# A change to a kernel

A Trainium2 kernel in Tile for eight cores. Each change is traced through the code before it is run; then its result is given, and at the end why.

## The inputs

From the reference program:

~~~python
kernel_name = 'mk_adj_resnorm_d2_adj_r2_12ec9a'
~~~

The reference program's inputs, by name, type and shape, before any split over the cores:

~~~text
x: bfloat16 [4096, 128]
adj: bfloat16 [4096, 4096]
L0_gnn_gcn_w: bfloat16 [128, 128]
L0_gnn_gcn_b: bfloat16 [128]
L0_gnn_ln_g: bfloat16 [128]
L0_gnn_ln_b: bfloat16 [128]
L0_gnn_w_in: bfloat16 [128, 512]
L0_gnn_conv_w: bfloat16 [256, 4]
L0_gnn_conv_b: bfloat16 [256]
L0_gnn_w_xp: bfloat16 [256, 40]
L0_gnn_w_dt: bfloat16 [8, 256]
L0_gnn_b_dt: bfloat16 [256]
L0_gnn_A_log: bfloat16 [256, 16]
L0_gnn_D_skip: bfloat16 [256]
L0_gnn_w_out: bfloat16 [256, 128]
L1_gnn_x2: bfloat16 [4096, 128]
L1_gnn_eps1: bfloat16 [1]
L1_gnn_eps2: bfloat16 [1]
L1_gnn_W1: bfloat16 [3, 128, 128]
L1_gnn_b1: bfloat16 [3, 128]
L1_gnn_W2: bfloat16 [3, 128, 128]
L1_gnn_b2: bfloat16 [3, 128]
L1_gnn_Wm: bfloat16 [128, 256]
L1_gnn_bm: bfloat16 [128]
~~~

## The kernel

This version passes the check below.

~~~python
import numpy as np
from concourse import bass, mybir
dt = mybir.dt
BF, F32 = dt.bfloat16, dt.float32
ACT = mybir.ActivationFunctionType
OP = mybir.AluOpType
G = [list(range(8))]
NCH = 4
def input_shard_spec():
    return {}
def replay(streams, order):
    code = {"p": "PE", "a": "ACT", "d": "DVE", "g": "POOL"}
    for g in streams.values():
        next(g)
    for item in order.split():
        try:
            streams[item[:-1]].send(code[item[-1]])
        except StopIteration:
            pass
ORDER = """
t0p t0p e0d t0p e0a e0d t0p hp e0a hd f0p f0p f0p f0p vd f0p f0p f0p sd f0p up sd f0a ud ca f0p sd f0a up cd
f0p sd cg ua f0a ud f0a f0d f0p t1p f0d f0a t1p e1a f0a e1d t1p f0a f0d e1a t1p f0p e1a f1p f0d f1p f1p f0a f1p
f0a f0d f1p f0p f1p f0a f1p f1p f0d t2p f1a f0g t2p e2a f1p f1a e2a t2p xd B0g B0d P0p e2a P0d f1p B0g M0p M0p
f1a P0p t2p B0g B0d B0d f1a P0a z0p f1d e2a P0p S0d B0g f1p P0a f2p f2p z0d f1a O0g M0p H0a f1a f2p P0p z0a f2p
f1a B0g f2p P0a f2p f2p f1a S0d P0p z0a f2p P0a O0p z0a f1d P0p H0a O0g M0p S0d P0a f1p P0p f1a O0p S0d M0p O0g
H0a f1a P0a f1a f1d M0p wd H0a P0p f2d O0p O0g z0d P0a f1p z0d f1a t3p S0d P0p e3a f2p O0p f1d M0p H0a f2a f3p
O0d P0a f1g f2p f2a P0p O0g f2a t3p P0a f2d P1p e3a S0d B1g O0p t3p P1a P0p B1g B1d t3p e3a P1p M0p B1g O0d H0a
O0p P1a e3d f2p P0a B1g P1p f2a P0p S0d wp P1a f3p f3p f2a f3p P0a f3p O0g P1p H0a f2a S0d f3p P1a f3p M1p f2a
f3p wa B1d P1p M1p H0a O0p O0g S1d P1a yp f3a P1p B1g f3p yp P1a S1d M1p f3a O1g H1a P1p yp P1a f2d S1d M1p H1a
B1g P1p f3p O1p P1a yp S1d O1g f3a M1p H1a P1p f3a f2p P1a S1d yp H1a f2a P1p M1p f2a f3d O1p O1g P1a M1p yp
f2a f2d S1d f2p H1a P1p f2a O0p O1p O1g P1a O1p f3p f2d O1a O1g O0a H1a S1d O0g P1p f2g f3a O1p O1g M1p P1a wp
yp wa g0d O1p O1g B2d P2p H1a f3a wp yp P2a wd B2g f3a O1p P2p yp f3a B2g S1d P2a M2p g0p yp B2g P2p S2d g0a
H1a M2p P2a yp B2g P2p f3d H2a M2p B2d P2a g0p f3p O2g B2d P2p f3a yp S2d P2a O1g yp f3a P2p f3a O2p S2d yp O2g
P2a O1p H2a M2p O1a P2p g0d B2g H2a S2d M2p f3a O2p P2a f3p yp f3a O2g g0d P2p H2a M2p f3d P2a yp O1g wd g0a
P2p f3g z2p S2d O2p O2g P2a z1p z1a P2p z2a O2p g0d B3g P3p B3d M2p P2a P3a m0d B3g P2p S2d H2a P2a P3p P3a B3g
P2p S2d m1a P3p P2a M2p g0g m1p g0g H2a O2a z2a S2d M3p H2a P3a B3g z2a P3p S3d m1a M3p H2a P3a B3g m0p z1a m0d
P3p H3a z1a M3p B3g O3d m0p O2d P3a O3p m0d z1a O2p P3p S3d B3g z2a m1p P3a m1a O2g P3p S3d H3a M3p P3a m1p m1a
O3g P3p z2d O2p H3a M3p P3a O2d m0p z2d z3p O2p z1d O2g P3p S3d z3a O3p z3a O3g z3a O2p S3d P3a M3p z3a P3p z1g
O2a O3p H3a z3d P3a M3p O2g O3g g1d P3p S3d g1p P3a z3g O3p g1a P3p g2d O3a M3p O3d P3a S3d g2p O3p O3g g1p g2a
O3p g2p S3d O3g g2d m0d O3p O3d ap g2d g1d g2a O3p g1d ap O3a g2d O3g g1a g2g ap g2g g1d g3d ap g1g g1g g3p g3a
g3p g3d g3d ap g3a ap g3d ap g3g ap g3g ap ap ap ap ap ap ap ap n0d n1a n0p n1p n0d n1a n0p n1p n0d n1a n0p n1p
n0d n1a q0p q0p q1p q1p q0d q1d q0a q1a q0a q1a q0d q1d q0g q1g
"""
def op(eng, cost=None, deps=(), out=(), acq=(), rel=(), chain=True, pen=None):
    if isinstance(eng, str):
        eng = [(eng, cost)]
    if isinstance(out, str):
        out = [(out, 0.0)]
    one = lambda v: (v,) if isinstance(v, str) else tuple(v)
    d = {"eng": eng, "deps": one(deps), "out": [(o, 0.0) if isinstance(o, str) else o for o in out],
         "acq": one(acq), "rel": one(rel), "chain": chain}
    if pen:
        d["pen"] = pen
    return d
def mm(cols, count=1):
    return (cols, count)
def ac(n, ptr=0, sb=0):
    return 0.051 + n / 1200 + 0.042 * sb + 0.093 * ptr
def dv(n, rate=1, ptr=0):
    return (62 + n / rate) / 960 + 0.06 * ptr
def kernel(tc, ins, outs):
    nc = tc.nc
    out = outs[0][:, :]
    ins = {n: t[tuple(slice(None) for _ in t.shape)] for n, t in ins.items()}
    V, S, P, T, Y = nc.vector, nc.scalar, nc.gpsimd, nc.tensor, nc.sync
    tabn = np.ones((8, 128, 1), np.float32)
    tabn[0] = 0.0
    table = nc.inline_tensor(tabn)
    with (
        tc.sbuf_pool(name="cst", bufs=1) as cst,
        tc.sbuf_pool(name="big", bufs=1) as big,
        tc.sbuf_pool(name="rot", bufs=2) as rot,
        tc.psum_pool(name="pw", bufs=3) as pw,
        tc.psum_pool(name="pe", bufs=2) as pe,
        tc.psum_pool(name="pb", bufs=2) as pb_,
        tc.psum_pool(name="py", bufs=1) as py_,
    ):
        def psw(shape=(128, 512), dtype=F32):
            return pw.tile(list(shape), dtype, tag="w", name="w")
        def rt_(shape, dtype, tag, bufs=4):
            return rot.tile(list(shape), dtype, tag=tag, name=tag, bufs=bufs)
        rcv = [big.tile([128, 8, 96], BF, name=f"rcv{k}") for k in range(NCH)]
        yr = [big.tile([128, 8, 32], BF, name=f"yr{k}") for k in range(NCH)]
        x1all = [big.tile([128, 8, 128], BF, name=f"x1all{k}") for k in range(NCH)]
        fin = [big.tile([128, 8, 256], BF, name=f"fin{i}") for i in range(2)]
        xh = [big.tile([128, 8, 256], BF, name=f"xh{i}") for i in range(2)]
        shared = [t[:] for t in xh + rcv + yr + x1all + fin]
        with tc.collective(replica_groups=G, shared_outs=shared, sems=16) as cc:
            sem = list(cc.sems)
            def send(o, i, rearrange=None, repeat=None):
                s = sem.pop()
                inc = cc.remote_dma_broadcast_einops(o, i, remote_sem=s, rearrange=rearrange, repeat=repeat)
                cc.wait_inc(s, inc, acquire=[o])
            S.preload_act_table_set("natural_log_exp_and_others")
            ones = cst.tile([128, 128], BF, name="ones")
            V.memset(ones[:], 1.0)
            wrm = rt_([128, 512], BF, "hs", 5)
            V.memset(wrm[:], 1.0)
            ident = cst.tile([128, 128], BF, name="ident")
            P.affine_select(out=ident[:], in_=ones[:], pattern=[[1, 128]], compare_op=OP.is_equal,
                            fill=0.0, base=0, channel_multiplier=-1)
            pid = Y.partition_id()
            adjr = [big.tile([128, 4096], BF, name=f"adjr{k}", tag="A", bufs=4) for k in range(NCH)]
            adjh = big.tile([12, 4096], BF, name="adjh")
            def ld(name, shape, src, eng, dtype=BF, **kw):
                t = cst.tile(list(shape), dtype, name=name)
                eng.dma_start(out=t[:], in_=src, **kw)
                return t
            row = lambda n: ins[n].rearrange("(o k) -> o k", o=1)
            col = lambda n: ins[n].rearrange("(p o) -> p o", o=1)
            xsh = rt_([128, 4, 128], BF, "bT", 5)
            Y.dma_start(out=xsh[:], in_=ins["x"].rearrange("(c b p) d -> c b p d", c=8, p=128)[bass.ds(pid, 1), :, :, :].rearrange("o b p d -> (o p) b d"))
            gcn_w = ld("gcn_w", [128, 128], ins["L0_gnn_gcn_w"][:, :], S)
            for i in range(4):
                Y.dma_start(out=adjr[0][:, 1024 * i:1024 * i + 1024], in_=ins["adj"][bass.ds(pid * 128, 128), 1024 * i:1024 * i + 1024])
            w_in = ld("w_in", [128, 512], ins["L0_gnn_w_in"][:, :], S)
            Y.dma_start(out=adjh[0:3, :], in_=ins["adj"][bass.ds((pid * 128 + 4093) % 4096, 3), :])
            _ = [
                Y.dma_start(out=adjh[3 * k:3 * k + 3, :], in_=ins["adj"][bass.ds(pid * 128 + 1024 * k - 3, 3), :]) for k in range(1, NCH)]
            pv = cst.tile([128, 16], BF, name="pv")
            Y.dma_start(out=pv[:, 0:1], in_=col("L0_gnn_gcn_b"))
            Y.dma_start(out=pv[:, 1:2], in_=col("L0_gnn_ln_g"))
            Y.dma_start(out=pv[:, 2:3], in_=col("L0_gnn_ln_b"))
            mk = ld("mk", [128, 1], table[bass.ds(pid, 1), :, :].rearrange("o p k -> (o p) k"), Y, dtype=F32)
            w_xp = ld("w_xp", [128, 2, 40], ins["L0_gnn_w_xp"].rearrange("(h p) k -> p h k", p=128), Y)
            w_dt = ld("w_dt", [8, 256], ins["L0_gnn_w_dt"][:, :], Y)
            convwb = ld("convwb", [128, 256, 4], ins["L0_gnn_conv_w"].partition_broadcast(128), Y)
            convb = ld("convb", [1, 256], row("L0_gnn_conv_b"), Y)
            brow = cst.tile([1, 288], BF, name="brow")
            V.memset(brow[:, 256:288], 0.0)
            Y.dma_start(out=brow[:, 0:256], in_=row("L0_gnn_b_dt"))
            alog = ld("alog", [32, 16], ins["L0_gnn_A_log"].rearrange("(s c) n -> s c n", s=8)[bass.ds(pid, 1), :, :].rearrange("o c n -> (o c) n"), Y)
            warm = psw()
            for i in range(7):
                T.matmul(warm[:, 0:512], lhsT=ones[:], rhs=wrm[:], start=True, stop=True)
            px_ = psw([128, 4, 128], BF)
            for b in range(4):
                T.transpose(px_[:, b, :], xsh[:, b, :], ident[:])
            xT = rt_([128, 4, 128], BF, "hc", 5)
            V.tensor_copy(out=xT[:], in_=px_[:])
            pw_ = psw([128, 4, 128])
            for b in range(4):
                T.matmul(pw_[:, b, :], lhsT=xT[:, b, :], rhs=gcn_w[:], start=True, stop=True)
            for i in range(2):
                xw = rt_([128, 2, 128], BF, "hc", 5)
                V.tensor_copy(out=xw[:], in_=pw_[:, 2 * i:2 * i + 2, :])
                send(xh[i][:], xw[:].rearrange("p b d -> p (b d)"), repeat="R p f -> S p R f")
            P.memset(adjr[1][:, 0:2], 0.0)
            for k in range(1, NCH):
                Y.dma_start(out=adjr[k][:], in_=ins["adj"][bass.ds(pid * 128 + 1024 * k, 128), :])
            Dbc = ld("Dbc", [128, 256], ins["L0_gnn_D_skip"].partition_broadcast(128), Y)
            w_out = ld("w_out", [128, 2, 128], ins["L0_gnn_w_out"].rearrange("(h p) k -> p h k", p=128), Y)
            xown = ld("xown", [128, NCH, 128], ins["x"].rearrange("(k r) d -> k r d", k=NCH)[:, bass.ds(pid * 128, 128), :].rearrange("k p d -> p k d"), Y)
            bmb = ld("bmb", [128, 128], ins["L1_gnn_bm"].partition_broadcast(128), Y)
            W1 = ld("W1", [128, 3, 128], ins["L1_gnn_W1"].rearrange("l e d -> e l d"), Y)
            W2 = ld("W2", [128, 3, 128], ins["L1_gnn_W2"].rearrange("l e d -> e l d"), Y)
            Wm = ld("Wm", [128, 256], ins["L1_gnn_Wm"][:, :], Y)
            pv2 = cst.tile([128, 8], BF, name="pv2")
            for i in range(3):
                Y.dma_start(out=pv2[:, 2 + i:3 + i], in_=ins["L1_gnn_b1"][i, :].rearrange("(p o) -> p o", o=1))
                Y.dma_start(out=pv2[:, 5 + i:6 + i], in_=ins["L1_gnn_b2"][i, :].rearrange("(p o) -> p o", o=1))
            Y.dma_start(out=pv2[:, 0:1], in_=ins["L1_gnn_eps1"].partition_broadcast(128))
            Y.dma_start(out=pv2[:, 1:2], in_=ins["L1_gnn_eps2"].partition_broadcast(128))
            cen = cst.tile([128, 128], BF, name="cen")
            V.tensor_scalar(out=cen[:], in0=ident[:], scalar1=-1.0 / 128, scalar2=None, op0=OP.add)
            onesm = cst.tile([128, 128], BF, name="onesm")
            V.memset(onesm[:], 1.0 / 128)
            onef = cst.tile([128, 1], F32, name="onef")
            V.memset(onef[:], 1.0)
            c40 = cst.tile([128, 1], F32, name="c40")
            V.memset(c40[:], 40.0)
            epsb = cst.tile([128, 1], F32, name="epsb")
            V.memset(epsb[:], 1e-5)
            sel0 = cst.tile([128, 8], BF, name="sel0")
            sel = cst.tile([128, 8], BF, name="sel")
            P.affine_select(out=sel0[:], in_=ones[:, 0:8], pattern=[[-16, 8]], compare_op=OP.is_ge,
                            fill=0.0, base=0, channel_multiplier=1)
            P.affine_select(out=sel[:], in_=sel0[:], pattern=[[16, 8]], compare_op=OP.is_ge,
                            fill=0.0, base=15, channel_multiplier=-1)
            pvf = cst.tile([128, 3], F32, name="pvf")
            wc = cst.tile([128, 4, 256], BF, name="wc")
            negA = cst.tile([32, 16], F32, name="negA")
            selA = cst.tile([96, 4, 8, 16], BF, name="selA")
            V.memset(selA[:], 0.0)
            selC = cst.tile([96, 8, 16], BF, name="selC")
            P.affine_select(out=selC[:], in_=ones[0:96, :].rearrange("p (c n) -> p c n", c=8), pattern=[[0, 8], [-1, 16]],
                            compare_op=OP.is_equal, fill=0.0, base=-80, channel_multiplier=1)
            W288 = cst.tile([128, 2, 288], BF, name="W288")
            adjT = big.tile([128, 32, NCH, 132], BF, name="adjT")
            uT = [big.tile([128, 256], BF, name=f"uT{k}") for k in range(NCH)]
            duT = [big.tile([128, 256], BF, name=f"duT{k}") for k in range(NCH)]
            szT = [big.tile([128, 256], BF, name=f"szT{k}") for k in range(NCH)]
            res = [big.tile([128, 128], F32, name=f"res{k}") for k in range(NCH)]
            resP = [big.tile([128, 2, 128], F32, name=f"resP{q}") for q in range(2)]
            hTs = [big.tile([128, 131], BF, name=f"hT{k}") for k in range(NCH)]
            def both(o, i, e):
                if e == "DVE":
                    V.tensor_copy(out=o, in_=i)
                else:
                    S.activation(out=o, in_=i, func=ACT.Copy)
            EV = lambda n: [("ACT", ac(n)), ("DVE", dv(n))]
            def transposes(k):
                ps = {}
                def tp():
                    for g in range(4):
                        yield op("PE", mm(1024), deps=f"adj{k}{g}" if k == 0 else f"adj{k}", acq="w", out=f"tp{k}{g}", chain=False)
                        ps[g] = psw([128, 8, 128], BF)
                        for j in range(8):
                            b = g * 8 + j
                            T.transpose(ps[g][:, j, :], adjr[k][:, b * 128:(b + 1) * 128], ident[:])
                def ev():
                    for g in range(4):
                        e = yield op(EV(1024), deps=f"tp{k}{g}", rel="w", out=f"adjT{k}{g}", chain=False, pen=(0, (0.8)))
                        both(adjT[:, g * 8:(g + 1) * 8, k, 4:132], ps[g][:], e)
                return tp(), ev()
            def setup0():
                yield op("DVE", 0.08, deps="pv", out="pvf")
                V.tensor_copy(out=pvf[:], in_=pv[:, 0:3])
            def setup3():
                yield op("ACT", 0.11, deps="alog")
                S.activation(out=negA[:], in_=alog[:], func=ACT.Exp)
                yield op("DVE", 0.08)
                V.tensor_scalar(out=negA[:], in0=negA[:], scalar1=-1.0, scalar2=None, op0=OP.mult)
                yield op("POOL", 0.78, out="selA")
                P.affine_select(out=selA[0:32].rearrange("p g c n -> p (g c) n"), in_=negA[:].unsqueeze(1).to_broadcast([32, 32, 16]),
                                pattern=[[-1, 32], [0, 16]], compare_op=OP.is_equal, fill=0.0, base=0, channel_multiplier=1)
            def setup():
                for k in range(4):
                    yield op("DVE", 0.34, deps="convw", out=f"wc{k}")
                    V.tensor_tensor(out=wc[:, k, :], in0=w_in[:, 0:256], in1=convwb[:, :, k], op=OP.mult)
            def setup2():
                wxT = cst.tile([8, 2, 128], BF, name="wxT")
                yield op("PE", mm(256), deps="wxp", acq="w")
                ps = psw([8, 2, 128], BF)
                for h in range(2):
                    T.transpose(ps[:, h, :], w_xp[:, h, 0:8], ident[:])
                e = yield op(EV(256), rel="w")
                both(wxT[:], ps[:], e)
                yield op("PE", mm(512), acq="w")
                ps = psw([128, 2, 256])
                for h in range(2):
                    T.matmul(ps[:, h, :], lhsT=wxT[:, h, :], rhs=w_dt[:], start=True, stop=True)
                e = yield op(EV(512), rel="w")
                both(W288[:, :, 0:256], ps[:], e)
                yield op("DVE", 0.1, out="W288")
                V.tensor_copy(out=W288[:, :, 256:288], in_=w_xp[:, :, 8:40])
            def halos():
                yield op("PE", mm(384, 32), deps="halo", acq="w")
                ps = psw([128, 32, 12], BF)
                for b in range(32):
                    T.transpose(ps[:, b, :], adjh[:, b * 128:(b + 1) * 128], ident[0:12, 0:12])
                yield op("DVE", dv(384), rel="w", out="halos")
                V.tensor_copy(out=adjT[:, :, :, 1:4], in_=ps[:].rearrange("p b (k r) -> p b k r", k=NCH))
            def silu(ps, o, deps=(), rel=(), out=()):
                e_ = yield op([("ACT", 0.45), ("DVE", dv(256))], deps=deps, pen=(0, (0.3)))
                e = rt_([128, 256], F32, "ve", 8)
                if e_ == "ACT":
                    S.activation(out=e[:], in_=ps, func=ACT.Relu, bias=c40[:])
                else:
                    V.tensor_scalar(out=e[:], in0=ps, scalar1=40.0, scalar2=0.0, op0=OP.add, op1=OP.max)
                yield op("ACT", ac(256, sb=1))
                S.activation(out=e[:], in_=e[:], func=ACT.Exp, scale=-1.0, bias=c40[:])
                yield op("ACT", ac(256, 1, 1))
                S.activation(out=e[:], in_=e[:], func=ACT.Ln, bias=onef[:])
                yield op("ACT", ac(256, sb=1))
                S.activation(out=e[:], in_=e[:], func=ACT.Exp, scale=-1.0)
                yield op("DVE", dv(256), rel=rel, out=out)
                V.tensor_tensor(out=o, in0=ps, in1=e[:], op=OP.mult)
            def front(k):
                n = 131
                for i in range(2):
                    for g in range(4):
                        yield op("PE", mm(4 * n), deps=[f"x{i}", f"adjT{k}{g}", "halos"], acq="w" if i + g == 0 else ())
                        if i + g == 0:
                            pa = psw()
                        for r in range(2 * g, 2 * g + 2):
                            for a in range(2):
                                T.matmul(pa[:, 0:n], lhsT=xh[i][:, r, 128 * a:128 * a + 128], rhs=adjT[:, 4 * r + 2 * i + a, k, 1:132],
                                         start=(i + r + a == 0), stop=(i == 1 and r == 7 and a == 1))
                e = yield op([("ACT", ac(n, 1)), ("DVE", dv(n, 1, 1))], deps="pvf", rel="w", pen=(0.1, 0))
                hr = rt_([128, 131], BF, "hr")
                if e == "DVE":
                    V.tensor_scalar(out=hr[:], in0=pa[:, 0:n], scalar1=pvf[:, 0:1], scalar2=0.0, op0=OP.add, op1=OP.max)
                else:
                    S.activation(out=hr[:], in_=pa[:, 0:n], func=ACT.Relu, bias=pvf[:, 0:1])
                yield op("PE", mm(n), acq="w")
                p3 = psw()
                T.matmul(p3[:, 0:n], lhsT=cen[:], rhs=hr[:], start=True, stop=True)
                yield op("ACT", ac(n))
                sq = rt_([128, 131], BF, "sq")
                S.activation(out=sq[:], in_=p3[:, 0:n], func=ACT.Square)
                yield op("PE", mm(n), acq="w")
                p4 = psw()
                T.matmul(p4[:, 0:n], lhsT=onesm[:], rhs=sq[:], start=True, stop=True)
                yield op("ACT", ac(n, 1), rel="w")
                rs = rt_([128, 131], F32, "rs")
                S.activation(out=rs[:], in_=p4[:, 0:n], func=ACT.Ln, bias=epsb[:])
                yield op("ACT", ac(n, sb=1))
                S.activation(out=rs[:], in_=rs[:], func=ACT.Exp, scale=-0.5)
                yield op("DVE", dv(n, 1, 1) + dv(n, 4, 1) + (0.13 if k == 0 else 0), rel="w", out=f"hT{k}")
                hn = rt_([128, 131], BF, "hn")
                V.scalar_tensor_tensor(out=hn[:], in0=p3[:, 0:n], scalar=pvf[:, 1:2], in1=rs[:], op0=OP.mult, op1=OP.mult)
                hT = hTs[k]
                V.tensor_scalar(out=hT[:], in0=hn[:], scalar1=pvf[:, 2:3], scalar2=None, op0=OP.add)
                if k == 0:
                    V.tensor_scalar(out=hT[:, 0:3], in0=hT[:, 0:3], scalar1=mk[:], scalar2=None, op0=OP.mult)
                yield op("PE", mm(1280, 10), deps="wc3", acq="w")
                px = psw([128, 2, 128])
                for h in range(2):
                    T.matmul(px[:, h, :], lhsT=convb[:, h * 128:(h + 1) * 128], rhs=ones[0:1, :], start=(h == 0),
                             stop=False, skip_group_check=True)
                for h in range(2):
                    for j in range(4):
                        T.matmul(px[:, h, :], lhsT=wc[:, j, h * 128:(h + 1) * 128], rhs=hT[:, j:j + 128],
                                 start=False, stop=(j == 3), skip_group_check=True)
                u = rt_([128, 2, 128], BF, "u")
                yield from silu(px[:].rearrange("p h t -> p (h t)"), u[:].rearrange("p h t -> p (h t)"), rel="w")
                yield op("PE", mm(864), deps="W288", acq="w")
                pt = psw()
                T.matmul(pt[:, 0:288], lhsT=ones[0:1, :], rhs=brow[:], start=True, stop=False)
                for h in range(2):
                    T.matmul(pt[:, 0:288], lhsT=u[:, h, :], rhs=W288[:, h, :], start=False, stop=(h == 1))
                snd = rt_([128, 8, 96], BF, "snd")
                e = rt_([128, 256], F32, "se")
                e_ = yield op([("ACT", 0.45), ("DVE", dv(256))], pen=(0, (0.3)))
                if e_ == "ACT":
                    S.activation(out=e[:], in_=pt[:, 0:256], func=ACT.Relu, scale=-1.0, bias=c40[:])
                else:
                    V.tensor_scalar(out=e[:], in0=pt[:, 0:256], scalar1=40.0, scalar2=None, op0=OP.min)
                yield op("ACT", ac(256, sb=1))
                if e_ == "ACT":
                    S.activation(out=e[:], in_=e[:], func=ACT.Exp, scale=-1.0, bias=c40[:])
                else:
                    S.activation(out=e[:], in_=e[:], func=ACT.Exp)
                yield op("ACT", ac(256, 1, 1), out=f"sp{k}")
                S.activation(out=e[:], in_=e[:], func=ACT.Ln, bias=onef[:])
                e_ = yield op(EV(256), chain=False)
                both(snd[:, :, 64:96], pt[:, 256:288].unsqueeze(1).to_broadcast([128, 8, 32]), e_)
                yield op("PE", mm(256), acq="w")
                pu = psw([128, 2, 128], BF)
                for h in range(2):
                    T.transpose(pu[:, h, :], u[:, h, :], ident[:])
                yield op("ACT", ac(256), rel="w", out=f"uT{k}")
                S.activation(out=uT[k][:], in_=pu[:].rearrange("p h t -> p (h t)"), func=ACT.Copy)
                r8 = lambda ap: ap.rearrange("p (s c) -> p s c", s=8)
                yield op("DVE", dv(256) + dv(256, 2), deps=[f"uT{k}", f"sp{k}"], rel="w")
                V.tensor_tensor(out=snd[:, :, 0:32], in0=r8(pt[:, 0:256]), in1=r8(e[:]), op=OP.max)
                V.tensor_tensor(out=snd[:, :, 32:64], in0=snd[:, :, 0:32], in1=r8(uT[k][:]), op=OP.mult)
                yield op("POOL", 0.06, out=[(f"rcv{k}", 1.25)])
                send(rcv[k][:], snd[:], rearrange="R p S f -> S p R f")
            def zbranch(k):
                yield op("PE", mm(256), deps=f"hT{k}", acq="w")
                pz = psw()
                T.matmul(pz[:, 0:256], lhsT=hTs[k][:, 3:131], rhs=w_in[:, 256:512], start=True, stop=True)
                yield from silu(pz[:, 0:256], szT[k][:], rel="w")
                e = yield op([("DVE", dv(256, 2)), ("POOL", 0.55)], deps=[f"uT{k}", "mid"], out=f"z{k}", pen=(0.5, 0))
                (P if e == "POOL" else V).tensor_tensor(out=duT[k][:], in0=uT[k][:], in1=Dbc[:], op=OP.mult)
            hl = [None] * 4
            pyt = py_.tile([128, 2, 8, 32], F32, name="pyt")
            NU = 8
            def scan(k):
                rT, Cr, dA, pbt, hst, hct = {}, {}, {}, {}, {}, {}
                def prep():
                    for q in range(2):
                        yield op("PE", mm(512), deps=f"rcv{k}", acq=["e", "rT"])
                        pr = pe.tile([96, 4, 128], BF, tag="e", name="e")
                        for r in range(4):
                            T.transpose(pr[:, r, :], rcv[k][:, 4 * q + r, :], ident[:])
                        e = yield op(EV(512), rel="e", pen=(0, 0.4))
                        rT[q] = rt_([96, 512], BF, "rT", 2)
                        both(rT[q][:], pr[:].rearrange("p r t -> p (r t)"), e)
                        for g in range(4):
                            if g == 1:
                                yield op("PE", mm(512), acq="e")
                                pC = pe.tile([128, 512], F32, tag="e", name="e")
                                T.matmul(pC[:], lhsT=selC[:].rearrange("p c n -> p (c n)"), rhs=rT[q][:], start=True, stop=True)
                                e = yield op(EV(512), acq="Cr", rel="e", out=f"Cr{k}{q}", pen=(0, 0.4))
                                Cr[q] = rt_([128, 4, 128], BF, "Cr", 2)
                                both(Cr[q][:].rearrange("p r t -> p (r t)"), pC[:], e)
                            yield op("PE", mm(512), deps="selA", acq="e", rel=("rT" if g == 3 else ()))
                            pd = pe.tile([128, 512], F32, tag="e", name="e")
                            T.matmul(pd[:], lhsT=selA[:, g, :, :].rearrange("p c n -> p (c n)"), rhs=rT[q][:], start=True, stop=True)
                            yield op("ACT", ac(512), acq="dA", rel="e", out=f"dA{k}{q}{g}")
                            dA[q, g] = rt_([128, 512], F32, "dA", 5)
                            S.activation(out=dA[q, g][:], in_=pd[:], func=ACT.Exp)
                def bprod():
                    for q in range(2):
                        rs = slice(4 * q, 4 * q + 4)
                        for g in range(4):
                            e = yield op([("POOL", 1.0), ("DVE", 0.6)], deps=f"rcv{k}", acq="bT", out=f"bT{k}{q}{g}", chain=False, pen=(0, 1.0))
                            bT = rt_([128, 4, 8, 16], BF, "bT", 5)
                            (P if e == "POOL" else V).tensor_tensor(
                                out=bT[:], in0=rcv[k][:, rs, 32 + 8 * g:40 + 8 * g].unsqueeze(3).to_broadcast([128, 4, 8, 16]),
                                in1=rcv[k][:, rs, 64:80].unsqueeze(2).to_broadcast([128, 4, 8, 16]), op=OP.mult)
                            pbt[q, g, 0] = bT
                def bmm():
                    for q in range(2):
                        for g in range(4):
                            yield op("PE", mm(512), deps=f"bT{k}{q}{g}", acq="b", rel="bT", out=f"pb{k}{q}{g}", chain=False)
                            pb = pb_.tile([128, 4, 128], F32, tag="b", name="b")
                            for r in range(4):
                                T.matmul(pb[:, r, :], lhsT=pbt[q, g, 0][:, r, :, :].rearrange("p c n -> p (c n)"), rhs=ident[:],
                                         start=True, stop=True)
                            pbt[q, g] = pb
                def scans():
                    for q in range(2):
                        for g in range(4):
                            yield op("DVE", 1.15, deps=[f"dA{k}{q}{g}", f"pb{k}{q}{g}"] + ([f"hl{g}{2 * k + q - 1}"] if 2 * k + q else []),
                                     acq="hs", rel=["b", "dA"], out=f"hs{k}{q}{g}", chain=False)
                            hs = rt_([128, 4, 128], BF, "hs", 5)
                            hst[q, g] = hs
                            V.tensor_tensor_scan(out=hs[:].rearrange("p r t -> p (r t)"), data0=dA[q, g][:],
                                                 data1=pbt[q, g][:].rearrange("p r t -> p (r t)"),
                                                 initial=(0.0 if hl[g] is None else hl[g][:]), op0=OP.mult, op1=OP.add)
                def hls():
                    for q in range(2):
                        for g in range(4):
                            if not (k == NCH - 1 and q == 1):
                                yield op("ACT", 0.1, deps=f"hs{k}{q}{g}", out=f"hl{g}{2 * k + q}", chain=False)
                                hl[g] = rt_([128, 1], F32, f"hl{g}")
                                S.activation(out=hl[g][:], in_=hst[q, g][:, 3, 127:128], func=ACT.Copy)
                def outs_():
                    ys = rt_([128, 8, 32], BF, "ys")
                    py = pyt[:, k % 2, :, :]
                    for q in range(2):
                        rs = slice(4 * q, 4 * q + 4)
                        for g in range(4):
                            last = k == NCH - 1 and q == 1
                            e = yield op([("POOL", 1.11), ("DVE", 0.335)], deps=[f"hs{k}{q}{g}", f"Cr{k}{q}"], acq="hc",
                                         rel=["hs"] + (["Cr"] if g == 3 else []), pen=(0, 0.0 if last else 1.5), chain=False)
                            hc = rt_([128, 4, 128], BF, "hc", 5)
                            (P if e == "POOL" else V).tensor_tensor(out=hc[:], in0=hst[q, g][:], in1=Cr[q][:], op=OP.mult)
                            yield op("PE", mm(32, 6), rel="hc")
                            for r in range(4):
                                T.matmul(py[:, 4 * q + r, 8 * g:8 * g + 8], lhsT=hc[:, r, :], rhs=sel[:], start=True, stop=True)
                        e = yield op(EV(128))
                        both(ys[:, rs, :], py[:, rs, :], e)
                    yield op("POOL", 0.06, out=[(f"yr{k}", 0.95)])
                    send(yr[k][:], ys[:], rearrange="R p S f -> S p R f")
                return prep(), bprod(), bmm(), scans(), hls(), outs_()
            def lnorm(s, o):
                yield op("DVE", 0.45)
                st = rt_([128, 6], F32, "st")
                mv = rt_([128, 2], F32, "mv")
                rt = rt_([128, 1], F32, "rt")
                V.bn_stats(out=st[:], in_=s)
                V.bn_aggr(out=mv[:], in_=st[:])
                yield op("ACT", 0.4)
                S.activation(out=rt[:], in_=mv[:, 1:2], func=ACT.Ln, bias=epsb[:])
                S.activation(out=rt[:], in_=rt[:], func=ACT.Exp, scale=-0.5)
                yield op("DVE", dv(128, 2, 2))
                V.tensor_scalar(out=o, in0=s, scalar1=mv[:, 0:1], scalar2=rt[:], op0=OP.subtract, op1=OP.mult)
                return mv, rt
            def gate(k):
                yield op("DVE", 2 * dv(256, 2), deps=[f"yr{k}", f"z{k}"])
                yg = rt_([128, 256], BF, "yg")
                V.tensor_tensor(out=yg[:], in0=yr[k][:].rearrange("p s c -> p (s c)"), in1=duT[k][:], op=OP.add)
                V.tensor_tensor(out=yg[:], in0=yg[:], in1=szT[k][:], op=OP.mult)
                yield op("PE", mm(256), acq="w")
                pg = psw([128, 2, 128], BF)
                for h in range(2):
                    T.transpose(pg[:, h, :], yg[:, h * 128:(h + 1) * 128], ident[:])
                e = yield op(EV(256), rel="w")
                ygd = rt_([128, 2, 128], BF, "ygd")
                both(ygd[:], pg[:], e)
                yield op("PE", mm(256), acq="w")
                po = psw()
                for h in range(2):
                    T.matmul(po[:, 0:128], lhsT=ygd[:, h, :], rhs=w_out[:, h, :], start=(h == 0), stop=(h == 1))
                yield op("DVE", dv(128), rel="w")
                s1 = rt_([128, 128], F32, "s1")
                V.tensor_tensor(out=s1[:], in0=po[:, 0:128], in1=xown[:, k, :], op=OP.add)
                x1 = rt_([128, 128], BF, "x1")
                mv, rt = yield from lnorm(s1[:], x1[:])
                yield op("POOL", 0.06, out=[(f"x1{k}", 1.5)])
                send(x1all[k][:], x1[:], repeat="R p f -> S p R f")
                yield op("POOL", 1.15, deps="bmc", out=[(f"res{k}", 3.0)])
                P.tensor_scalar(out=res[k][:], in0=s1[:], scalar1=mv[:, 0:1], scalar2=rt[:], op0=OP.subtract, op1=OP.mult)
                P.tensor_tensor(out=res[k][:], in0=res[k][:], in1=bmc[:], op=OP.add)
                for a in range(2):
                    Y.dma_start(out=resP[k // 2][64 * (k % 2):64 * (k % 2) + 64, a, :], in_=res[k][a:128:2, :])
            WT = cst.tile([128, 8, 128], BF, name="WT")
            pvf2 = cst.tile([128, 8], F32, name="pvf2")
            bmc = cst.tile([128, 128], F32, name="bmc")
            def weights():
                yield op("DVE", 0.3, deps="late")
                V.tensor_copy(out=pvf2[:], in_=pv2[:])
                e2 = cst.tile([128, 2], F32, name="e2")
                V.tensor_scalar(out=e2[:], in0=pvf2[:, 0:2], scalar1=2.0, scalar2=None, op0=OP.add)
                for m, W in enumerate((W1, W2)):
                    yield op("PE", mm(384), acq="w")
                    ps = psw([128, 3, 128], BF)
                    for l in range(3):
                        T.transpose(ps[:, l, :], W[:, l, :], ident[:])
                    yield op("ACT", ac(384) + 0.2, rel="w")
                    S.activation(out=WT[:, m * 3, :], in_=ps[:, 0, :], func=ACT.Copy, scale=e2[:, m:m + 1])
                    S.activation(out=WT[:, m * 3 + 1:m * 3 + 3, :], in_=ps[:, 1:3, :], func=ACT.Copy)
                yield op("PE", mm(256), acq="w")
                ps = psw([128, 2, 128], BF)
                for m in range(2):
                    T.transpose(ps[:, m, :], Wm[:, m * 128:(m + 1) * 128], ident[:])
                yield op("DVE", 1.2, rel="w", out="WT")
                mw = cst.tile([128, 2], F32, name="mw")
                V.tensor_reduce(out=mw[:], in_=ps[:], axis=mybir.AxisListType.X, op=OP.add)
                V.tensor_scalar(out=mw[:], in0=mw[:], scalar1=1.0 / 128, scalar2=None, op0=OP.mult)
                for m in range(2):
                    V.tensor_scalar(out=WT[:, 6 + m, :], in0=ps[:, m, :], scalar1=mw[:, m:m + 1], scalar2=None, op0=OP.subtract)
                yield op("DVE", 0.5, out="bmc")
                mb = cst.tile([128, 1], F32, name="mb")
                V.tensor_reduce(out=mb[:], in_=bmb[:], axis=mybir.AxisListType.X, op=OP.add)
                V.tensor_scalar(out=mb[:], in0=mb[:], scalar1=1.0 / 128, scalar2=None, op0=OP.mult)
                V.tensor_scalar(out=bmc[:], in0=bmb[:], scalar1=mb[:], scalar2=None, op0=OP.subtract)
            def axmm(pa, xs, j0, j1, b0):
                for b in range(j0, j1):
                    T.matmul(pa[:].rearrange("p (k t) -> p k t", k=NCH), lhsT=xs[:, b - b0, :], rhs=adjT[:, b, :, 4:132],
                             start=(b == 0), stop=(b == 31))
            o = {}
            def mlp(m, pa):
                def half(q):
                    eng = ("DVE", "ACT")[q]
                    sl = slice(256 * q, 256 * q + 256)
                    c = (dv(256, 1, 1), ac(256, 1))[q]
                    yield op(eng, c, deps=[f"ax{m}"] + ([f"ev{m}"] if q else []), rel="w" if q else (), out=[] if q else [(f"ev{m}", -0.7)])
                    cur = rt_([128, 256], BF, f"ml{q}", 3)
                    both(cur[:], pa[0][:, sl], eng)
                    for l in range(3):
                        yield op("PE", mm(256), deps="WT", acq="w")
                        nxt = rt_([128, 256], BF, f"ml{q}", 3) if l < 2 else big.tile([128, 256], BF, name=f"o{m}{q}")
                        pm = psw()
                        T.matmul(pm[:, 0:256], lhsT=WT[:, m * 3 + l, :], rhs=cur[:], start=True, stop=True)
                        yield op(eng, c, rel="w", out=f"o{m}{q}{l}")
                        b = pvf2[:, 2 + 3 * m + l:3 + 3 * m + l]
                        if q == 0:
                            V.tensor_scalar(out=nxt[:], in0=pm[:, 0:256], scalar1=b, scalar2=0.0, op0=OP.add, op1=OP.max)
                        else:
                            S.activation(out=nxt[:], in_=pm[:, 0:256], func=ACT.Relu, bias=b)
                        cur = nxt
                    o[m, q] = cur
                return half(0), half(1)
            pax = {0: [None], 1: [None]}
            def ax2():
                for i in range(16):
                    yield op("PE", mm(1024), deps=["x2"] + [f"adjT{k}{g}" for k in range(NCH) for g in range(4)],
                             acq="w" if i == 0 else (), out="ax1" if i == 15 else ())
                    if i == 0:
                        pax[1][0] = psw()
                    axmm(pax[1][0], x2s[0], 2 * i, 2 * i + 2, 0)
            def ax1():
                for k in range(NCH):
                    for i in range(4):
                        yield op("PE", mm(1024), deps=[f"x1{k}", "o102", "o112", "hs310"], acq="w" if k == 0 and i == 0 else (),
                                 out="ax0" if k == NCH - 1 and i == 3 else ())
                        if k == 0 and i == 0:
                            pax[0][0] = psw()
                        axmm(pax[0][0], x1all[k], 8 * k + 2 * i, 8 * k + 2 * i + 2, 8 * k)
            outv = out.rearrange("(q kk r t a) d -> q kk t r (a d)", q=2, kk=2, r=8, t=64, a=2)
            def fina(q):
                yield op("PE", mm(256), deps=[f"o1{q}2", f"o0{q}2"], acq="w")
                pm = psw([128, 2, 128])
                for a in range(2):
                    T.matmul(pm[:, a, :], lhsT=o[1, q][:, a:256:2], rhs=WT[:, 7, :], start=(a == 0), stop=False,
                             skip_group_check=True)
                yield op("PE", mm(256), deps=[f"o0{q}2"])
                for a in range(2):
                    T.matmul(pm[:, a, :], lhsT=o[0, q][:, a:256:2], rhs=WT[:, 6, :], start=False, stop=True,
                             skip_group_check=True)
                xo = rt_([128, 2, 128], BF, "xo", 2)
                s2 = rt_([128, 2, 128], F32, "s2", 2)
                ss = rt_([128, 2], F32, "ss")
                rt = rt_([128, 2], F32, "rt2")
                yield op("DVE", dv(256), deps=[f"res{2 * q}", f"res{2 * q + 1}"], rel="w")
                V.tensor_tensor(out=s2[:], in0=pm[:], in1=resP[q][:], op=OP.add)
                yield op("ACT", 2 * ac(128, sb=1))
                sq = rt_([128, 128], F32, "sq2", 2)
                for a in range(2):
                    S.activation(out=sq[:], in_=s2[:, a, :], func=ACT.Square, accum_out=ss[:, a:a + 1])
                yield op("ACT", 0.35)
                S.activation(out=rt[:], in_=ss[:], func=ACT.Ln, scale=1.0 / 128, bias=epsb[:])
                S.activation(out=rt[:], in_=rt[:], func=ACT.Exp, scale=-0.5)
                yield op("DVE", 2 * dv(128, 2, 1))
                for a in range(2):
                    V.tensor_scalar(out=xo[:, a, :], in0=s2[:, a, :], scalar1=rt[:, a:a + 1], scalar2=None, op0=OP.mult)
                yield op("POOL", 0.06)
                send(fin[q][:], xo[:].rearrange("p a d -> p (a d)"), repeat="R p f -> S p R f")
                for kk in range(2):
                    Y.dma_start(out=outv[q, kk], in_=fin[q][64 * kk:64 * kk + 64, :, :])
            x2s = []
            def x2load():
                yield op("DVE", 0.05, deps=["rcv0", "adjT03"], out=[("x2", 9.0)])
                x2_sb = big.tile([128, 32, 128], BF, name="x2_sb", tag="A", bufs=4)
                x2s.append(x2_sb)
                V.memset(x2_sb[:, 0, 0:2], 0.0)
                Y.dma_start(out=x2_sb[:], in_=ins["L1_gnn_x2"].rearrange("(b p) d -> p b d", p=128))
            st = {"v": setup0(), "c": setup3(), "h": halos(), "s": setup(), "u": setup2(), "x": x2load(), "w": weights(), "y": ax2(), "a": ax1()}
            for k in range(NCH):
                st[f"t{k}"], st[f"e{k}"] = transposes(k)
                st[f"f{k}"] = front(k)
                st[f"z{k}"] = zbranch(k)
                st[f"g{k}"] = gate(k)
                for n, g in zip("PBMSHO", scan(k)):
                    st[f"{n}{k}"] = g
            st["m0"], st["m1"] = mlp(1, pax[1])
            st["n0"], st["n1"] = mlp(0, pax[0])
            st["q0"], st["q1"] = fina(0), fina(1)
            ET = mybir.EngineType
            with tc.manual_schedule(engines={ET.PE, ET.Activation, ET.DVE, ET.Pool}):
                replay(st, ORDER)
~~~

## The check

Each version is built for the chip and then run in the instruction-level simulator with its race detector on. The run must end, and the outputs must be finite and agree with the reference within bounds. A version can fail by a data race, a semaphore race, a deadlock, NaN or inf, wrong values, a read of memory that it has not written, or a refusal by the build. The simulator fills memory that was never written with NaN and refuses most reads of bytes that still belong to an earlier tile. Tile gives a tile its slot at its first write; tiles of one tag take their slots in the order in which the code first writes them, while other ready work may be reordered; a deadlock over slots is found when the kernel is built. The race detector takes semaphore waits and drains, with what follows from them, as order. Queue order serves between TensorE's matmuls and transposes, except in the row-tile case below; on another engine it does not order a compute instruction's write after an earlier compute instruction's read, whatever the distance. It also counts as data races, when nothing orders them, two engines on one PSUM bank and 32-partition quadrant, reads included; two matmuls from different row tiles of one tiling mode into one bank and quadrant; and two Pool instructions in which different Q7 cores both read or both write the same 16 partitions, the cores being counted from each operand's start partition. A wait on an engine's compute instruction covers its earlier compute instructions. Most reads of SBUF or PSUM bytes last written under another tensor's name are refused, padding included.

## Change 1, to the kernel above

~~~diff
--- before.py
+++ after.py
@@ -18,28 +18,28 @@
         except StopIteration:
             pass
 ORDER = """
-t0p t0p e0d t0p e0a e0d t0p hp e0a hd f0p f0p f0p f0p vd f0p f0p f0p sd f0p up sd f0a ud ca f0p sd f0a up cd
-f0p sd cg ua f0a ud f0a f0d f0p t1p f0d f0a t1p e1a f0a e1d t1p f0a f0d e1a t1p f0p e1a f1p f0d f1p f1p f0a f1p
-f0a f0d f1p f0p f1p f0a f1p f1p f0d t2p f1a f0g t2p e2a f1p f1a e2a t2p xd B0g B0d P0p e2a P0d f1p B0g M0p M0p
-f1a P0p t2p B0g B0d B0d f1a P0a z0p f1d e2a P0p S0d B0g f1p P0a f2p f2p z0d f1a O0g M0p H0a f1a f2p P0p z0a f2p
-f1a B0g f2p P0a f2p f2p f1a S0d P0p z0a f2p P0a O0p z0a f1d P0p H0a O0g M0p S0d P0a f1p P0p f1a O0p S0d M0p O0g
-H0a f1a P0a f1a f1d M0p wd H0a P0p f2d O0p O0g z0d P0a f1p z0d f1a t3p S0d P0p e3a f2p O0p f1d M0p H0a f2a f3p
-O0d P0a f1g f2p f2a P0p O0g f2a t3p P0a f2d P1p e3a S0d B1g O0p t3p P1a P0p B1g B1d t3p e3a P1p M0p B1g O0d H0a
-O0p P1a e3d f2p P0a B1g P1p f2a P0p S0d wp P1a f3p f3p f2a f3p P0a f3p O0g P1p H0a f2a S0d f3p P1a f3p M1p f2a
-f3p wa B1d P1p M1p H0a O0p O0g S1d P1a yp f3a P1p B1g f3p yp P1a S1d M1p f3a O1g H1a P1p yp P1a f2d S1d M1p H1a
-B1g P1p f3p O1p P1a yp S1d O1g f3a M1p H1a P1p f3a f2p P1a S1d yp H1a f2a P1p M1p f2a f3d O1p O1g P1a M1p yp
-f2a f2d S1d f2p H1a P1p f2a O0p O1p O1g P1a O1p f3p f2d O1a O1g O0a H1a S1d O0g P1p f2g f3a O1p O1g M1p P1a wp
-yp wa g0d O1p O1g B2d P2p H1a f3a wp yp P2a wd B2g f3a O1p P2p yp f3a B2g S1d P2a M2p g0p yp B2g P2p S2d g0a
-H1a M2p P2a yp B2g P2p f3d H2a M2p B2d P2a g0p f3p O2g B2d P2p f3a yp S2d P2a O1g yp f3a P2p f3a O2p S2d yp O2g
-P2a O1p H2a M2p O1a P2p g0d B2g H2a S2d M2p f3a O2p P2a f3p yp f3a O2g g0d P2p H2a M2p f3d P2a yp O1g wd g0a
-P2p f3g z2p S2d O2p O2g P2a z1p z1a P2p z2a O2p g0d B3g P3p B3d M2p P2a P3a m0d B3g P2p S2d H2a P2a P3p P3a B3g
-P2p S2d m1a P3p P2a M2p g0g m1p g0g H2a O2a z2a S2d M3p H2a P3a B3g z2a P3p S3d m1a M3p H2a P3a B3g m0p z1a m0d
-P3p H3a z1a M3p B3g O3d m0p O2d P3a O3p m0d z1a O2p P3p S3d B3g z2a m1p P3a m1a O2g P3p S3d H3a M3p P3a m1p m1a
-O3g P3p z2d O2p H3a M3p P3a O2d m0p z2d z3p O2p z1d O2g P3p S3d z3a O3p z3a O3g z3a O2p S3d P3a M3p z3a P3p z1g
-O2a O3p H3a z3d P3a M3p O2g O3g g1d P3p S3d g1p P3a z3g O3p g1a P3p g2d O3a M3p O3d P3a S3d g2p O3p O3g g1p g2a
-O3p g2p S3d O3g g2d m0d O3p O3d ap g2d g1d g2a O3p g1d ap O3a g2d O3g g1a g2g ap g2g g1d g3d ap g1g g1g g3p g3a
-g3p g3d g3d ap g3a ap g3d ap g3g ap g3g ap ap ap ap ap ap ap ap n0d n1a n0p n1p n0d n1a n0p n1p n0d n1a n0p n1p
-n0d n1a q0p q0p q1p q1p q0d q1d q0a q1a q0a q1a q0d q1d q0g q1g
+t0p t0p e0a t0p e0d t0p e0d e0a hp hd f0p f0p f0p f0p vd up f0p ud f0p f0p sd up sd f0p ua f0d ca sd f0p ud f0a
+sd f0p cd f0a cg f0a f0d f0p t1p f0a f0a t1p e1a e1d f0a t1p f0a f0d e1a t1p f0p e1d f1p f1p f1p f0d f1p f1p
+f0a f1p f0a f0d f0p f1p f0a f1p f0d t2p f1a f1p f0g t2p e2a e2a f2p xd P0p B0d B0g f1a P0a f2p f1p M0p B0g f1a
+P0p M0p f1a P0a t2p f1d B0g B0d P0p e2a t2p S0d B0g e2a f1p B0d M0p P0a t3p B0g f1a P0p H0a e3d f2p f1a f2p P0a
+O0g f2p f1a f2p S0d P0p f1a t3p P0a f2p e3a f1d f2p P0p S0d f1p P0a t3p H0a f1d P0p H0a f2d O0p f1a M0p wd f2p
+P0a M0p e3d O0g O0p f2a f1a P0p f1a S0d P0a f2p f2a P0p f2a f1p S0d P0a M0p f1a P0p H0a f3p f2d P0a f3p f3p f1d
+O0g H0a P0p f2p S0d P0a f1g M0p f2a P0p S0d t3p H0a f2a P1p P0a O0p O0g M0p e3a P1d O0p S0d B1g M1p P1p f2a f3p
+P1a f3p f3p B1d f2a P1p H0a O0a O0g wp H0a S1d f3p P1a f3p wa M1p P1p f3d O0p O0g O0p O0g P1a f2d wp f3p B1d
+B1g O0p H1a f3a f2p wa S1d O1g P1p M1p f2a f3p P1a B1g O0d f3a M1p S1d H1a P1p f2a wp f3a O0p P1a O1p O1g O0a
+f3d f2a P1p M1p S1d H1a O0g P1a f3p f2a P1p f3d O1p O1g H1a P1a wd O1p O1g f3a P1p f3a O1p P1d f2p f3a f2a S1d
+B1g B1g P1p O1a M1p P1a z2p z2a f2d P1p H1a O1g M1p f3d P1a yp S1d z2a P1p f2g f3p z2a P1a O1p S1d B1g yp z2a
+M1p H1a P2p f3d yp H1a P2d f3a yp B2d B2g B2g f3a P2p f3a yp S1d P2a B2g M2p yp S2d B2g P2p H1a M2p P2a yp B2g
+O1d P2p H2a M2p wd P2a O1p yp z2d O1g S2d P2p f3p yp P2a B2g f3a O1p O1d P2p H2a f3d M2p P2a O1p B2g yp S2d P2p
+yp f3g O2g P2a O1d yp S2d H2a P2p O1g M2p P2a O2p B3d P3p B3g H2a M2p P3a P2p S2d yp P2a yp B3d O2g P2p H2a M2p
+z2d P2a O2p O2g z0p B3d yp z0a S2d P2p z0a yp P2a P3p z0a z1p m0d P2p H2a S2d M2p m1a O2p O2g P2a O2p B3g m0p
+P3a m0d M3p H2a z0a S2d P3p O2a O2g m0p z1a P3a B3g S3d O2p z1a M3p H2a P3p z1a B3g P3a m0d M3p z1a z0d P3p H3a
+S3d O3g m0p m1p P3a m1a P3p z0g m0d m1p H3a O3p P3a O3d M3p O2g z3p g0d m1a O3p P3p S3d g0p P3a B3g O2p g0a P3p
+S3d g0p H3a M3p P3a O3g P3p S3d M3p H3a O3p O3g g0d M3p O2d O3p g0d P3a m1p O2p O3a z1d m1a P3p O3g z3d g0a z1d
+O2d P3a g0d z3a O2p g1d O3p g0g P3p O2a g0g S3d z3a g1p P3a z3a O2g P3p S3d g1a O3g M3p P3a g1p ap g2d S3d O3p
+O3g ap O3p g1d ap O3d g1d g2p O3p ap g2d O3a g1a z3d O3g g2p g2d z3g g1d g2d g1g g1g g3d g2a g3p g2d g3a g2g
+g2g g3p ap g3d g3d ap ap g3a ap g3d g3g ap g3g ap ap ap ap ap ap ap n0d n1a n1p n0p n1a n0d n1p n0p n1a n0d n1p
+n0p n1a n0d q1p q1p q0p q0p q1d q0d q1a q0a q1a q0a q1d q0d q1g q0g
 """
 def op(eng, cost=None, deps=(), out=(), acq=(), rel=(), chain=True, pen=None):
     if isinstance(eng, str):
@@ -416,7 +416,7 @@
                     for q in range(2):
                         for g in range(4):
                             if not (k == NCH - 1 and q == 1):
-                                yield op("ACT", 0.1, deps=f"hs{k}{q}{g}", out=f"hl{g}{2 * k + q}", chain=False)
+                                yield op("ACT", 0.1, deps=f"hs{k}{q}{g}", out=[f"hl{g}{2 * k + q}", (f"hle{k}{q}{g}", -0.4)], chain=False)
                                 hl[g] = rt_([128, 1], F32, f"hl{g}")
                                 S.activation(out=hl[g][:], in_=hst[q, g][:, 3, 127:128], func=ACT.Copy)
                 def outs_():
@@ -426,7 +426,7 @@
                         rs = slice(4 * q, 4 * q + 4)
                         for g in range(4):
                             last = k == NCH - 1 and q == 1
-                            e = yield op([("POOL", 1.11), ("DVE", 0.335)], deps=[f"hs{k}{q}{g}", f"Cr{k}{q}"], acq="hc",
+                            e = yield op([("POOL", 1.11), ("DVE", 0.335)], deps=[f"hs{k}{q}{g}", f"Cr{k}{q}"] + ([] if last else [f"hle{k}{q}{g}"]), acq="hc",
                                          rel=["hs"] + (["Cr"] if g == 3 else []), pen=(0, 0.0 if last else 1.5), chain=False)
                             hc = rt_([128, 4, 128], BF, "hc", 5)
                             (P if e == "POOL" else V).tensor_tensor(out=hc[:], in0=hst[q, g][:], in1=Cr[q][:], op=OP.mult)
~~~

### Trace

1. Inventory.
 - Hunk 1 replaces `ORDER`. It touches every replayed generator and so the order in which tags `w` (3 PSUM slots), `e` (2), `b` (2), `hs`, `hc`, `bT`, `dA` (5 each), `rT` and `Cr` (2 each) are first written.
 - Hunk 2 gives `hls` a second output name, `hle{k}{q}{g}`.
 - Hunk 3 gives `outs_` a dependency on that name, except in the last half chunk. No shape, index, tile or semaphore count moves.

2. Hunks 2 and 3. Do the new names reach an instruction? `replay` does `streams[item[:-1]].send(code[item[-1]])` and drops the yielded dict. `deps`, `out`, `acq`, `rel` and `pen` emit nothing, and only the sent engine matters. `out` here is a list of a string and a pair, which `op` accepts. So everything rests on the string.

3. What can the string break? The code after each yield runs when its token arrives. Tile takes dependences from that program order, so a read placed before its write would read old or unwritten bytes. A tile placed when all slots of its tag await later readers would deadlock if those readers depend on it or stand behind it on an in-order engine. A missing final token would drop a send.

4. Front of chunk 0. There are four `t0p`, four `e0`, then `hp hd`, before the first `f0p`. `vd` precedes the biased evacuation `f0d`. The four `sd` (wc) precede the twelfth-to-sixteenth steps' convolution matmul, and `up ud up ua ud` (W288) precedes the `pt` matmul. `front` has 30 yields: 8 PE groups, evacuation, p, a, p, a, a, d, p, five for silu, p, then e, a, a, snd, p, a, d, g. The f0 tokens give 8 p, d, p, a, p, a, a, d, p, four a, d, p, d, a, a, d, p, a, d, g. That is 30, and `f0g` sends `rcv0`. Chunks 1 to 3 end in `f1g`, `f2g`, `f3g` likewise.

5. Could a front group read `adjT` early? `f2p` starts after only two `e2a`. Its first two calls use g=0 and g=1, which exist. The third comes after the other two `e2a`. `f3p` runs three times after three `e3` tokens, and its fourth follows the fourth `e3` token, an `e3a`. The order holds in each.

6. Carry of the scan. `initial=... hl[g][:]` is taken at emission, so S number n needs H number n-4 before it. S5 (`S0d`, q=1, g=0) comes after H1, H2 and H3. S9, the first `S1d`, follows the eighth `H0a`, so it takes H5's tile. S13 follows the first `H1a`; S17 follows the fifth; S25, the first `S3d`, follows the fifth `H2a`. `S3d` number 4 needs the eighth `H2a`, and lies behind it. The four `H3a` each follow their own `S3d`.

7. Could an O token multiply by a wrong or absent tile? `O0g` number 1 follows H1 and the `Cr` evacuation at P0's sixth token. O2 to O4 each follow their own H. `O1g` number 1 is interleaved before O0's eighth product, but each generator keeps its own `hst` and `Cr`. O3's product number 5 needs `Cr[1]`, P3's 18th token, the `P3a` shortly before it. Each product finds its operands.

8. Slots of `hs`. S6 needs a free slot among 5: O1 and O2 are emitted. S17 sees tiles up to 12 released by `O1g` number 4. Near the end, at `S3d` number 4, the seventh and eighth O2 products are still outstanding. Does that block? Live tiles are 23, 24 and 27, since O3's first two products already freed 25 and 26. Number 28 is the fourth of 5. This relies on slots coming from a free pool rather than by rotation. The passing kernel itself shows that: its `ax2` tile holds one `w` slot while many others are allocated. It closes.

9. Slots of `bT`, `b`, `dA`. M n needs S n-2: M3 follows S1, M9 (`M1p`) follows S7, M19 follows S17, M25 follows S23. B n needs M n-5: B6 follows M1, B8 follows M3, `B3d` (25) follows M20. dA6 follows S1, and dA9 follows S4. For `Cr`, chunk 1's first tile follows O0's fourth product. None is short.

10. Slots of `w`. Around chunk 2's front: f2's `pa`, f1's `p3` and `p4` fill three, and the next `t2p` follows the `f1a` that frees `p4`. At `z2p`, f2's `pt`, f3's `px` and z2 make three; `f2d` and `f3d` free two before `yp` and `f3p`. The late `f3p` for `pu` comes after `z2d` freed z2's bank. `m0p` follows `m1a`, the last reader of the ax2 bank, and shares the three with z0 and z1. Then z1, m1 and z3 fill three, and g0 follows an `m1a`. No allocation has its only release behind it.

11. The tail. There are 16 `yp` before `m0d`. `x2` is written by `xd`, a fifth tile of tag `A`, after `adjr[0]`'s transposes were emitted. For `ap`: the first four read `x1all[0]` after `g0g`; numbers 5 to 8 follow `g1g`, 9 to 12 follow `g2g`, 13 to 16 follow `g3g`; sixteen in all. The last `wd` (bmc) precedes every gate's residual. `n1a` now stands before `n0d`, so ACT reads the ax1 bank first. Both engines read one PSUM bank and quadrant, which the Trainium skill's page "PSUM — Partial Sum Buffer" calls a collision even for reads. Tile orders same-bank accesses of two engines within one tensor, whichever comes first, so the swap changes only the direction.

12. Sends. xh 2, rcv 4, yr 4, x1all 4, fin 2 make 16, equal to `sems=16`. `sem.pop()` follows emission order, which changed, but one program serves all eight cores, so sender and receiver still agree. Swapping `q1` before `q0` moves `fin[1]` first, with its own slices of `outv`.

13. PSUM banks otherwise: `w` 3, `e` 2, `b` 2, `pyt` 1, eight in all, unchanged. O1 and O0 matmuls share `pyt` with disjoint columns, and every matmul there has `start=True, stop=True`, so cleared bits harm nothing.

14. Weighing. No early read, wrong carry, missing send or slot cycle was found. The riskiest new access is `S3d` number 4 taking an `hs` slot while two O2 products wait; the early O3 products at `O3g` and `O3d` close it. The forecast is a pass, with residual doubt over a miscount in the long string.

Verdict before the run: it passes the check (chance of passing: 88 in 100).

### Result

The version passed the check.

## Why change 1 passed

A near version deadlocked:

~~~text
concourse.bass_interp.DeadlockException: Deadlock detected!
Tile hs_1047 (needed by I-1048, InstTensorScalarPtr from kernel.py::412) is waiting for a slot of tag 'hs' (without tag= or offset=, a tile's tag is its name) of pool 'rot' (bufs=5); all of that tag's slots are held by hs_1001, hs_878, hs_914, hs_946, hs_958.
Tile b_1068 (needed by I-1069, InstMatmult from kernel.py::402) is waiting for a slot of tag 'b' (without tag= or offset=, a tile's tag is its name) of pool 'pb' (bufs=2); all of that tag's slots are held by b_1036, b_989.
If the tiles on a line above must be live at the same time, raise bufs= for their tag or give some of them another tag.
[cut]
~~~

From that version to this one (the hunks that bear on the fault; 2 others are left out):

~~~diff
--- before.py
+++ after.py
@@ -19,26 +19,26 @@
             pass
 ORDER = """
-t0p t0p e0d t0p e0a t0p e0a hp e0a hd f0p f0p f0p f0p vd f0p f0p f0p sd f0p up sd f0a ud ca f0p sd f0a up cd
-f0p sd cg f0a ua f0a ud f0d f0p t1p f0d f0a t1p e1d f0a f0a f0d t1p e1d t1p e1a f0p e1a f0d f1p f1p f1p f0a f1p
-f0a f0d f0p f1p f0a f1p f1p f0d f1p t2p f1a f0g f1p t2p e2a f1a e2a xd P0p B0g f1p f1a B0g B0d B0d t2p P0a B0d
-M0p f1a e2a P0p B0d M0p t2p B0d P0a f2p e2a f1d f2p P0p S0d f1p P0a z1p P0p z1d H0a O0g f2p f1d P0a f2p f2p z1a
-f2p S0d f1a P0p z1a f2p f2p P0a M0p f2d f1a P0p B0g S0d z1a f2p M0p f2a O0p f1a P0a z1d M0p H0a f1d H0a f2p P0p
-S0d O0g f2a f1p P0a t3p f1a wd P0p f2a e3d M0p f1a O0p O0g P0a O0p O0g H0a f1a P0p f2d t3p f1a S0d P0a f1p O0p
-f1a P0p e3a f2p z1g f1d M0p P0a f1g f2d t3p H0a f2a S0d P0p e3a t3p P1p B1d B1g P0a f3p f3p P1a S0d B1g P0p f2a
-M0p P1p P0a f3p B1g B1d P1a M1p e3a S1d P1p B1g P1a f3p S0d z2p f2a P1p O1g H0a H0a M1p z2a f3p P1a f3p f2d M1p
-B1g H0a z2a P1p S1d O0a f2p P1a O0g f3p f2a P1p B1d z2a f3p O1p P1a O1g M1p f3d O0p S1d f2a f3p P1p f3a f2a O1p
-P1a S1d M1p O1g f2a P1p z2a P1a z2d M1p H1a O0d H1a P1p H1a H1a S1d f2p O1p O1g O0p f2a O0g O1p f3p f3a P1d M1p
-O1a f3a z0p z2g f2d H1a P1p O0p z0d O1g P1a yp f3d z0a P1p S1d f3p z0a f2g P1a O1p yp f3d O0g z0a H1a S1d P1p
-f3a B2g P2p P1a M1p yp P2a z0d S1d M2p f3a P2p H1a z3p f3a yp P2a z0d yp f3d O1g z3a S2d B2g P2p H1a z3a O1p
-O1g M2p P2a f3p z3a B2d P2p O2g H2a O1p z3a yp P2a z3d M2p f3a O1g P2p S2d O2p P2a yp f3a yp B2g S2d H2a f3a
-P2p yp f3a O2g P2a B2d M2p H2a O1p P2p S2d O1a M2p B2g P2a O2p f3p O0p P2p f3a O2d O0a O1g yp B2g H2a P2a f3d
-M2p S2d O2p P2p f3g O0g B2g wp P2a yp wa P2p O2d g0d M2p P2a B3g O2p z3d yp g1d H2a O2a P2p S2d O2g g0p yp P2a
-g0a P3p S2d M2p B3g H2a P3a O2p g0p P2p P3p B3g g0d P2a M3p O2d g1p H2a g0d yp P3a S2d g0a O2p O2g P3p g1a yp
-P3a yp S3d H2a O2p O2g P3p M3p P3a g0d M3p O3g m0d O2p H3a m1a P3p S3d g1p O2a wp P3a O2g g0g O3p wa P3p S3d
-B3g H3a P3a wp O3g M3p P3p S3d H3a P3a B3g O3p P3p g1d H3a O3d P3a B3g M3p wd O3p P3p O3g P3a M3p S3d m1p P3p
-m1a m0p B3g P3a O3p m1p m0d O3a m1a P3p S3d O3g M3p P3a m0p m1p m1a P3p S3d B3g O3p P3a m0d O3g M3p g2d m0p S3d
-g2p O3p O3d m0d g2a g2p O3p O3g wd ap g1d g0g O3p ap g2d g1a g2d O3a g1d ap O3g g2a g1g g1g g2d ap g3d g2g g2g
-g3p ap g3a g3p ap g3d g3d ap ap g3a ap g3d g3g ap g3g ap ap ap ap ap ap n0d n1a n1p n0p n1a n0d n1p n0p n1a n0d
-n1p n0p n1a n0d q1p q1p q0p q1d q0p q0d q1a q1a q0a q1d q0a q1g q0d q0g
+t0p t0p e0a t0p e0d t0p e0d e0a hp hd f0p f0p f0p f0p vd up f0p ud f0p f0p sd up sd f0p ua f0d ca sd f0p ud f0a
+sd f0p cd f0a cg f0a f0d f0p t1p f0a f0a t1p e1a e1d f0a t1p f0a f0d e1a t1p f0p e1d f1p f1p f1p f0d f1p f1p
+f0a f1p f0a f0d f0p f1p f0a f1p f0d t2p f1a f1p f0g t2p e2a e2a f2p xd P0p B0d B0g f1a P0a f2p f1p M0p B0g f1a
+P0p M0p f1a P0a t2p f1d B0g B0d P0p e2a t2p S0d B0g e2a f1p B0d M0p P0a t3p B0g f1a P0p H0a e3d f2p f1a f2p P0a
+O0g f2p f1a f2p S0d P0p f1a t3p P0a f2p e3a f1d f2p P0p S0d f1p P0a t3p H0a f1d P0p H0a f2d O0p f1a M0p wd f2p
+P0a M0p e3d O0g O0p f2a f1a P0p f1a S0d P0a f2p f2a P0p f2a f1p S0d P0a M0p f1a P0p H0a f3p f2d P0a f3p f3p f1d
+O0g H0a P0p f2p S0d P0a f1g M0p f2a P0p S0d t3p H0a f2a P1p P0a O0p O0g M0p e3a P1d O0p S0d B1g M1p P1p f2a f3p
+P1a f3p f3p B1d f2a P1p H0a O0a O0g wp H0a S1d f3p P1a f3p wa M1p P1p f3d O0p O0g O0p O0g P1a f2d wp f3p B1d
+B1g O0p H1a f3a f2p wa S1d O1g P1p M1p f2a f3p P1a B1g O0d f3a M1p S1d H1a P1p f2a wp f3a O0p P1a O1p O1g O0a
+f3d f2a P1p M1p S1d H1a O0g P1a f3p f2a P1p f3d O1p O1g H1a P1a wd O1p O1g f3a P1p f3a O1p P1d f2p f3a f2a S1d
+B1g B1g P1p O1a M1p P1a z2p z2a f2d P1p H1a O1g M1p f3d P1a yp S1d z2a P1p f2g f3p z2a P1a O1p S1d B1g yp z2a
+M1p H1a P2p f3d yp H1a P2d f3a yp B2d B2g B2g f3a P2p f3a yp S1d P2a B2g M2p yp S2d B2g P2p H1a M2p P2a yp B2g
+O1d P2p H2a M2p wd P2a O1p yp z2d O1g S2d P2p f3p yp P2a B2g f3a O1p O1d P2p H2a f3d M2p P2a O1p B2g yp S2d P2p
+yp f3g O2g P2a O1d yp S2d H2a P2p O1g M2p P2a O2p B3d P3p B3g H2a M2p P3a P2p S2d yp P2a yp B3d O2g P2p H2a M2p
+z2d P2a O2p O2g z0p B3d yp z0a S2d P2p z0a yp P2a P3p z0a z1p m0d P2p H2a S2d M2p m1a O2p O2g P2a O2p B3g m0p
+P3a m0d M3p H2a z0a S2d P3p O2a O2g m0p z1a P3a B3g S3d O2p z1a M3p H2a P3p z1a B3g P3a m0d M3p z1a z0d P3p H3a
+S3d O3g m0p m1p P3a m1a P3p z0g m0d m1p H3a O3p P3a O3d M3p O2g z3p g0d m1a O3p P3p S3d g0p P3a B3g O2p g0a P3p
+S3d g0p H3a M3p P3a O3g P3p S3d M3p H3a O3p O3g g0d M3p O2d O3p g0d P3a m1p O2p O3a z1d m1a P3p O3g z3d g0a z1d
+O2d P3a g0d z3a O2p g1d O3p g0g P3p O2a g0g S3d z3a g1p P3a z3a O2g P3p S3d g1a O3g M3p P3a g1p ap g2d S3d O3p
+O3g ap O3p g1d ap O3d g1d g2p O3p ap g2d O3a g1a z3d O3g g2p g2d z3g g1d g2d g1g g1g g3d g2a g3p g2d g3a g2g
+g2g g3p ap g3d g3d ap ap g3a ap g3d g3g ap g3g ap ap ap ap ap ap ap n0d n1a n1p n0p n1a n0d n1p n0p n1a n0d n1p
+n0p n1a n0d q1p q1p q0p q0p q1d q0d q1a q0a q1a q0a q1d q0d q1g q0g
 """
 def op(eng, cost=None, deps=(), out=(), acq=(), rel=(), chain=True, pen=None):
~~~

Nothing starves because `ORDER` emits both last readers of an `hs` tile, the `hls` copy and the `outs_` product, early enough for each new scan to get one of five slots. Tokens choose engine and position; `replay` drops the `deps` and `out` names.

Counting scans by chunk position (S1–S8 chunk 0, S9 on chunk 1), this version has the first `H1a` before S10 and `O0d`, product 8, before S11. At S11 only S10 is still held.

The near version's string emits no `H1a` until after S12. At S11, which a count of tiles and instructions through the string from hs_946 makes hs_1047, the five held tiles are S6, S7, S9, S8, S10, which fits the ids 878, 914, 946, 958, 1001. S6's product is an `O0d` behind S11 on DVE. S7's and S8's wait on Pool behind S11's own product. S9 and S10 await `H1a`, behind a `P1a` on ACT that needs a `P1p` on PE. That `P1p` stands behind the `M1p` wanting b_1068, and b_989 and b_1036 are read by S11 and S12. That closes the ring. The deciding rule is in the message: all slots of the tag are held. Tile found it while building, so nothing reaches a chip.

The trace in hindsight. Step 8 decided it: it counted `hs` slots, at S6, S17 and S28, and its counts recompute. It did not count S9 to S12, where the near version starved; step 7 adds that products 2 to 4 follow their own H and that `O1g` number 1 precedes product 8, and step 6 places the carries.

Step 4's "twelfth-to-sixteenth steps'" should be the sixteenth step alone, where the convolution matmul stands; the order it claims holds. Step 11 is false in "`n1a` now stands before `n0d`, so ACT reads the ax1 bank first": the string still ends its `ap` run with `n0d n1a`, so DVE reads that bank first; only later pairs swap, on other tiles.

Step 8 takes free-pool slots from "The passing kernel itself shows that", an inference; the pass bears it out, since by rotation S28 would wait for S23's slot, and S23's product is an `O2d` behind S28 on DVE. The pass settles the doubt over a miscount.

To carry over. When a hand-ordered instruction string is replaced, count the live tiles of each tag at every allocation, including where chunks overlap, and for each holder find whether its last reader on any in-order engine stands behind the waiting instruction.
